# A change to a kernel

A Trainium2 kernel in raw Bass. Each change is traced through the code before it is run; then its result is given, and at the end why.

## The inputs

From the reference program:

~~~python
kernel_name = 'mk_recurrent_d1_jaxref_r8_22ec8c'
~~~

The reference program's inputs, by name, type and shape:

~~~text
L0_attn_x: float32 [4, 1024, 128]
L0_attn_Wqkv: float32 [384, 128]
L0_attn_Wout: float32 [128, 128]
L0_ffn_wqkv: float32 [2, 128, 1536]
L0_ffn_q_scale: float32 [2, 64]
L0_ffn_k_scale: float32 [2, 64]
L0_ffn_wo: float32 [2, 512, 128]
L0_ffn_ln_g: float32 [2, 128]
L0_ffn_ln_b: float32 [2, 128]
L0_ffn_w1: float32 [2, 128, 682]
L0_ffn_b1: float32 [2, 682]
L0_ffn_w2: float32 [2, 341, 128]
L0_ffn_b2: float32 [2, 128]
~~~

## The kernel

This version passes the check below. Parts that the changes do not touch are left out, as marked.

~~~python
from contextlib import ExitStack
import numpy as np
import concourse.bass as bass
from concourse import mybir
from concourse.alu_op_type import AluOpType as ALU
ACT = mybir.ActivationFunctionType
AX_X = mybir.AxisListType.X
F32 = mybir.dt.float32
F32R = mybir.dt.float32r
BF16 = mybir.dt.bfloat16
I32 = mybir.dt.int32
P = 128
BATCH, SEQ, DIM = 4, 1024, 128
TOKENS = BATCH * SEQ
TILES = TOKENS // P
TPB = SEQ // P
CHUNK = 512
CHUNKS = TOKENS // CHUNK
CPB = SEQ // CHUNK
TPC = CHUNK // P
ROW = SEQ + 1
DEPTH = 2
HEADS, HD, WIN = 8, 64, 64
INNER = HEADS * HD
HID = int(DIM * 4 * 2 / 3)
PARTS = [(c, min(P, HID - c)) for c in range(0, HID, P)]
NPART = len(PARTS)
AH, AHD, ABLK = 16, 8, 32
GROUPS, INGRP = 4, 4
BLKS = P // ABLK
VW = AHD + 1
NEG = -1e30
EPS = 1e-5
EXP_AND_LN = 6
def live(n, k, count):
    return not isinstance(n, int) or 0 <= n + k < count
def wait(eng, sem, value):
    if not isinstance(value, int) or value > 0:
        eng.wait_ge(sem, value)
def steps(first, last, step):
    for n in range(first, last + 1):
        step(n, n % 2)
def build(nc, a, out):
    with ExitStack() as ctx:
        def sb(name, shape, dt=F32):
            return ctx.enter_context(nc.sbuf_tensor(name, shape, dt))
        def sem(name):
            return ctx.enter_context(nc.semaphore(name))
        X = sb("X", [P, TOKENS])
        XS = [sb(f"XS{i}", [P, BATCH * ROW]) for i in range(2)]
        D = sb("D", [P, TOKENS])
        A_OUT = sb("A_OUT", [P, TOKENS])
# ... lines 53 to 55 left out
        mean_w = sb("mean_w", [P, P])
# ... lines 57 to 70 left out
        w1 = sb("w1", [P, 2, 2 * HID], F32R)
        w2 = sb("w2", [P, NPART, DIM])
        vecs = sb("vecs", [P, 3])
        b1 = sb("b1", [P, 2 * NPART])
        bias1 = sb("bias1", [P, 2 * NPART])
        scales = sb("scales", [P, 2, HD])
        split = sb("split", [P, 2, 2, CHUNK], F32R)
        sq = sb("sq", [P, 2, CHUNK])
        lnlog = sb("lnlog", [P, 2, CHUNK])
        tA = sb("tA", [P, CHUNK])
        tB = sb("tB", [P, CHUNK])
# ... lines 82 to 93 left out
        floor = sb("floor", [P, 3])
        centre_w = sb("centre_w", [P, P])
        amax = sb("amax", [P, 2, AH])
        nmax = sb("nmax", [P, 2, HEADS])
        rsum = sb("rsum", [P, 2, HEADS])
        rinv = sb("rinv", [P, 2, HEADS])
        prob = sb("prob", [P, 2, 2, CHUNK])
        pT = sb("pT", [P, 2, CHUNK])
# ... lines 102 to 108 stand in the diff
        qA, kR = XS[1], D
        qst, xst = kT[:, :, 0, 0:P], qT
# ... lines 111 to 116 stand in the diff
        ps = ctx.enter_context(nc.psum_tensor("ps", [P, 8, CHUNK], F32))
        const_in = sem("const_in")
        ltab_in = sem("ltab_in")
        lnx_in = [sem(f"lnx_in{i}") for i in range(CHUNKS // 2)]
        ident_in = sem("ident_in")
# ... lines 122 to 142 left out
        w1_made = sem("w1_made")
        bias_made = sem("bias_made")
        bias_mm = sem("bias_mm")
        ln_mean = sem("ln_mean")
        ln_centred = sem("ln_centred")
        ln_squared = sem("ln_squared")
# ... lines 149 to 154 stand in the diff
        ffn_lo = sem("ffn_lo")
        ffn_g = sem("ffn_g")
        ffn_a = sem("ffn_a")
        ffn_gelu = sem("ffn_gelu")
        ffn_hid = sem("ffn_hid")
        ffn_y = sem("ffn_y")
        x_new = sem("x_new")
# ... lines 162 to 186 left out
        l_v = sem("l_v")
# ... lines 188 to 209 left out
        l_exp = [sem("l_exp0"), sem("l_exp1")]
# ... lines 211 to 213 left out
        l_pTe = [sem("l_pTe0"), sem("l_pTe1")]
# ... lines 215 to 217 left out
        gate_x = sem("gate_x")
        gate_silu = sem("gate_silu")
        gate_mul = sem("gate_mul")
        gate_out = sem("gate_out")
        stored = sem("stored")
        block = ctx.enter_context(nc.Block())
        def x_before_local(L):
            return CHUNKS + L * (TILES + CHUNKS)
        def x_before_ffn(L):
# ... lines 227 to 232 stand in the diff
            return xs_before_local(L) + 32 * TILES
        def shifted(xs, j, width):
            per = SEQ // width
# ... lines 236 to 241 stand in the diff
        def _(sp):
            sp.dma_start(ident[:], a["ident"]).then_inc(ident_in, 16)
            for j in range(CHUNKS):
                sp.dma_start(part(D, j, CHUNK), part(a["xT"], j, CHUNK)).then_inc(lnx_in[j // 2], 16)
            loads = [(raw[:, 0:4 * P], a["awt"][:, 0:4 * P]), (mask_in, a["masks"]),
                     (hmask[:], a["hmask"]), (pmask[:], a["pmask"]), (arot[:], a["arot"]),
                     (awv[:], a["awt"][:, 4 * P:5 * P]), (awo[:], a["awo"])]
            for dst, src in loads:
                sp.dma_start(dst, src).then_inc(const_in, 16)
            sp.dma_start(ltab[:], a["ltab"]).then_inc(ltab_in, 16)
            def load_attn(L):
                sp.dma_start(raw[:], a["wqkv"][L]).then_inc(attn_in, 16)
                sp.dma_start(scales[:], a["scales"][L]).then_inc(attn_in, 16)
            def load_wo(L):
                sp.dma_start(wo[:], a["wo"][L].rearrange("(c p) n -> p c n", p=P)).then_inc(wo_in, 16)
            def load_ffn(L):
                sp.dma_start(raw1[:], a["w1"][L]).then_inc(ffn_in, 16)
                for c, (u, n) in enumerate(PARTS):
                    sp.dma_start(w2[0:n, c, :], a["w2"][L, u:u + n, :]).then_inc(ffn_in, 16)
                sp.dma_start(vecs[:], a["vecs"][L]).then_inc(ffn_in, 16)
                sp.dma_start(b1[:], a["b1"][L]).then_inc(ffn_in, 16)
# ... lines 263 to 280 left out
            for L in range(DEPTH):
# ... lines 282 to 296 left out
                def v_shifted(m):
                    if 0 <= m < TILES:
# ... lines 299 to 301 left out
                        sp.dma_start(VB[0:64, nxt, :], V[64:P, (base + m + 1) % 3, :]).then_inc(v_prev[nxt], 16)
# ... lines 303 to 310 left out
                if L == 0:
                    sp.wait_ge(zeros_made, 2)
                    sp.wait_ge(windows_zero, 1)
                    sp.dma_start(kT[:, 0, :, 0:WIN], kT[:, 1, :, P:P + WIN]).then_inc(k_prev[0], 16)
                    sp.dma_start(VB[0:64, 0, :], V[64:P, 0, :]).then_inc(v_prev[0], 16)
                steps(-0, TILES - 1 + 3, back)
                sp.wait_ge(x_new, x_before_ffn(L))
                sp.wait_ge(xs_dma, xs_before_ffn(L))
                if L + 1 < DEPTH:
                    load_wo(L + 1)
                    before = x_before_ffn(L) + 1
                    for done in range(before, before + CHUNKS):
                        copy_shifted(XS[0], done - before, CHUNK, done, xs_before_ffn(L) + 32 * (done - before))
# ... lines 324 to 336 stand in the diff
                return nc.tensor.matmul(o, l, r, start=start, stop=stop, skip_group_check=True)
            def mm3(o, l_hi, l_lo, r_hi, r_lo):
                mm(o, l_hi, r_hi, True, False)
                mm(o, l_hi, r_lo, False, False)
                return mm(o, l_lo, r_hi, False, True)
# ... lines 342 to 345 left out
            def centred(j):
                pe.wait_ge(lnx_in[j // 2], 32)
                wait(pe, x_new, j - 1)
                mm(ps[:, 4 + j % 2, :], centre_w[:], part(D, j, CHUNK)).then_inc(x_centred, 1)
            def variance(j):
                pe.wait_ge(x_squared, j + 1)
                wait(pe, x_log, j - 1)
                mm(ps[:, 6 + j % 2, :], mean_w[:], sq[:, j % 2, :]).then_inc(x_var, 1)
# ... lines 354 to 375 left out
            def a_tile(n, par):
                nxt = 1 - par
                if live(n, 1, TILES):
# ... lines 379 to 383 left out
                    for g in range(GROUPS):
                        for b in range(BLKS):
                            last = mm(ps[32 * b:32 * b + 32, g, 0:P],
# ... lines 387 to 393 left out
                if live(n, 0, TILES):
                    pe.wait_ge(a_exp, n + 1)
                    wait(pe, a_pTe, n)
                    for g in range(GROUPS):
                        last = turn(ps[:, 5, g * P:(g + 1) * P], pA[:, par, g * P:(g + 1) * P])
                    last.then_inc(a_pT, 1)
                if live(n, 1, TILES):
                    wait(pe, a_vexp, n + 1)
                    for b in range(BLKS):
                        last = mm(ps[:, 4, P * b:P * b + P], xst[:, nxt, b, :], awv[:])
# ... lines 404 to 418 left out
            def layer(L, tail):
# ... lines 420 to 473 left out
                def scores(m):
                    if 0 <= m < TILES:
# ... lines 476 to 491 left out
                        for s in range(4):
                            for w, grp in ((0, 0), (1, 1), (1, 0), (0, 1)):
                                last = mm(ps[half[w], 4 + grp, s * P:(s + 1) * P],
# ... lines 495 to 498 left out
                def probs_turned(m, grp):
                    if 0 <= m < TILES:
                        pe.wait_ge(l_prob[grp], base + m + 1)
                        wait(pe, l_pTe[1 - grp], base + m + grp)
                        for s in range(4):
                            last = turn(ps[:, 6, s * P:(s + 1) * P], prob[:, m % 2, grp, s * P:(s + 1) * P])
                        last.then_inc(l_pT[grp], 1)
                def output(m):
                    if 0 <= m < TILES:
# ... lines 508 to 516 left out
                        for c in range(4):
                            last = mm(ps[:, 3, 0:P], wo[:, c, :], oT[:, m % 2, c * P:(c + 1) * P], c == 0, c == 3)
                        last.then_inc(l_y, 1)
                def values_summed(m):
                    if 0 <= m < TILES:
# ... lines 522 to 528 left out
                        for s in range(4):
                            for w in range(2):
                                for grp in range(2):
                                    h = 2 * s + grp
                                    vv = (V[:, (base + m + 1) % 3] if w else VB[:, m % 2])[:, h * HD:(h + 1) * HD]
                                    last = mm(ps[64 * grp:64 * grp + 64, 7, s * P + 64 * w:s * P + 64 * w + 64],
                                              vv, pT[:, grp, s * P + 64 * w:s * P + 64 * w + 64])
                        last.then_inc(l_o, 1)
                def local(n, par):
                    q_projected(n + 3)
                    k_turned(n)
                    k_projected(n + 2)
                    probs_turned(n - 2, 1)
                    scores(n)
                    q_turned(n + 1)
                    v_projected(n + 1)
                    values_summed(n - 2)
                    output(n - 3)
                    probs_turned(n - 1, 0)
                def bias_products():
                    pe.wait_ge(l_exp[0], 4 * (base + TILES))
                    pe.wait_ge(ffn_in, 16 * N_FFN * (L + 1))
                    for c in range(2 * NPART):
                        u, n = PARTS[c % NPART]
                        u += (c // NPART) * HID
                        last = mm(ps[0:n, 4, c:c + 1], raw1[:, u:u + n], vecs[:, 1:2])
                    last.then_inc(bias_mm, 1)
                if L == 0:
                    pe.wait_ge(a_sub, TILES)
                    local(-3, 1)
                    a_tile(TILES - 1, 1)
                    a_tile(TILES, 0)
                    steps(-2, -2, local)
                else:
# ... lines 563 to 625 stand in the diff
        @block.scalar
        def _(act):
            def load_exp_and_ln():
                act.add_instruction(mybir.InstLoadActFuncSet(name=nc.get_next_instruction_name(),
                                                             engine=mybir.EngineType.Activation,
                                                             act_func_set_id=EXP_AND_LN))
            def squares(j):
                act.wait_ge(x_centred, j + 1)
                wait(act, x_var, j - 1)
                nc.scalar.activation(sq[:, j % 2, :], ps[:, 4 + j % 2, :], ACT.Square).then_inc(x_squared, 1)
            def log_variance(j):
                act.wait_ge(x_var, j + 1)
                nc.scalar.activation(logvar[:, j % 2, :], ps[:, 6 + j % 2, :], ACT.Ln, bias=floor[:, 2:3]).then_inc(x_log, 1)
            def inverse_std(j):
                act.wait_ge(x_log, j + 1)
                wait(act, x_new, j - 1)
                nc.scalar.activation(rstd_b[:, j % 2, :], logvar[:, j % 2, :], ACT.Exp, scale=-0.5).then_inc(x_rstd, 1)
            def high(j):
                act.wait_ge(x_new, j + 1)
                wait(act, a_qk_mm, 4 * (j - 1))
                nc.scalar.activation(split[:, j % 2, 0, :], part(X, j, CHUNK), ACT.Copy).then_inc(a_hi, 1)
# ... lines 647 to 688 left out
            for L in range(DEPTH):
# ... lines 690 to 710 left out
                def probs_copied(m, grp):
                    if 0 <= m < TILES:
                        act.wait_ge(l_pT[grp], base + m + 1)
                        wait(act, l_o, base + m)
                        nc.scalar.activation(pT[:, grp, :], ps[:, 6, :], ACT.Copy).then_inc(l_pTe[grp], 1)
                def o_copied(m):
                    if 0 <= m < TILES:
                        act.wait_ge(l_o, base + m + 1)
                        wait(act, l_y, base + m - 1)
                        nc.scalar.activation(oT[:, m % 2, :], ps[:, 7, :], ACT.Copy).then_inc(l_oe, 1)
# ... lines 721 to 725 left out
                def norm_log(m):
                    if 0 <= m < TILES:
                        act.wait_ge(l_floor, base + m + 1)
                        nc.scalar.activation(lognt[:, 1, :], lognt[:, 0, :], ACT.Ln,
                                             bias=floor[:, 1:2]).then_inc(l_log, 1)
# ... lines 731 to 736 left out
                def exponentials(m, grp):
                    if 0 <= m < TILES:
                        act.wait_ge(l_max[grp], base + m + 1)
                        for s in range(4):
                            col = slice(grp * 4 + s, grp * 4 + s + 1)
                            nc.scalar.activation(prob[:, m % 2, grp, s * P:(s + 1) * P],
                                                 ps[:, 4 + grp, s * P:(s + 1) * P], ACT.Exp, bias=nmax[:, m % 2, col],
                                                 accum_out=rsum[:, m % 2, col]).then_inc(l_exp[grp], 1)
                def local(n, par):
                    k_squared(n + 2)
                    probs_copied(n - 2, 1)
                    q_squared(n + 3)
                    norm_floor(n + 2)
                    q_copied(n + 1)
                    norm_log(n + 2)
                    norm_inverse(n + 2)
                    exponentials(n, 0)
                    exponentials(n, 1)
                    probs_copied(n - 1, 0)
                    k_copied(n + 1)
                    o_copied(n - 2)
                if L > 0:
# ... lines 759 to 814 stand in the diff
            def centre(base, j, src, bank):
                dve.wait_ge(ln_mean, base + j + 1)
                v.tensor_tensor(part(D, j, CHUNK), src, ps[:, bank, :], ALU.subtract).then_inc(ln_centred, 1)
            dve.wait_ge(ones_made, 1)
            v.memset(floor[:, 0:1], -1e-24)
            v.memset(floor[:, 1:2], 1e-24)
            v.memset(floor[:, 2:3], EPS)
            v.tensor_scalar(mean_w[:], ones[:], 1.0 / DIM, None, ALU.mult).then_inc(mean_made, 1)
            dve.wait_ge(ident_in, 16)
            dve.wait_ge(mean_made, 1)
            v.tensor_tensor(centre_w[:], ident[:], mean_w[:], ALU.subtract).then_inc(const_made, 1)
            v.tensor_copy(ident_bf[:], ident[:])
            def clear_first(xs):
                for b in range(BATCH):
                    last = v.memset(xs[64:P, b * ROW:b * ROW + 1], 0.0)
                last.then_inc(zeros_made, 1)
# ... lines 831 to 862 left out
            def a_tile(n, par):
# ... lines 864 to 879 left out
                if live(n, 0, TILES):
# ... lines 881 to 885 left out
                    v.tensor_tensor(oA[:, par, :].rearrange("p (h c) -> p h c", h=AH), o[:, :, 0:AHD],
                                    rinvA[:, par, :].unsqueeze(2).broadcast_to([P, AH, AHD]), ALU.mult).then_inc(a_on, 1)
            def attn_tables(L, i):
                dve.wait_ge(ltab_in, 16)
                dve.wait_ge(attn_in, 32 * (L + 1))
                sc = scales[:, i, :].unsqueeze(1).broadcast_to([P, TPB, HD])
                tab, rot = [t.rearrange("p i (n d) -> p i n d", d=HD) for t in (ltab, lrot)]
                v.tensor_tensor(rot[:, 2 * i], tab[:, 2 * i], sc, ALU.mult)
                for half in range(2):
                    d, o = slice(32 * half, 32 * half + 32), slice(32 - 32 * half, 64 - 32 * half)
                    v.tensor_tensor(rot[:, 2 * i + 1, :, d], tab[:, 2 * i + 1, :, d], sc[:, :, o], ALU.mult)
            def attn_hi(L):
                v.tensor_copy(wqkv[:, 0, :], raw[:]).then_inc(wqkv_hi, 1)
            def attn_lo(L):
                dve.wait_ge(wqkv_hi, 1 + L)
                v.tensor_tensor(wqkv[:, 1, :], raw[:], wqkv[:, 0, :].bitcast(F32), ALU.subtract).then_inc(wqkv_made, 1)
            steps(-1, 6, a_tile)
            attn_tables(0, 0)
            steps(7, 12, a_tile)
            attn_tables(0, 1)
            steps(13, 18, a_tile)
            attn_hi(0)
# ... lines 908 to 916 stand in the diff
            def ffn_bias(L):
                dve.wait_ge(bias_mm, 1 + L)
                n_last = PARTS[-1][1]
                full = lambda t: t.rearrange("p (s c) -> p s c", s=2)[:, :, 0:NPART - 1]
                rest = lambda t: t.rearrange("p (s c) -> p s c", s=2)[0:n_last, :, NPART - 1:NPART]
                v.tensor_tensor(full(bias1[:]), full(ps[:, 4, 0:2 * NPART]), full(b1[:]), ALU.add)
                v.tensor_tensor(rest(bias1[:]), rest(ps[:, 4, 0:2 * NPART]), rest(b1[:]), ALU.add).then_inc(bias_made, 1)
            def layer(L, tail):
                dve.wait_ge(wqkv_made, 1 + L)
                base = L * TILES
                def row8(tab, m, off, width):
                    return lrot[:, tab, bass.ds((m % TPB) * HD + off, width)].unsqueeze(1).broadcast_to([P, HEADS, width])
                def input_high(m):
                    if 0 <= m < TILES:
                        if L and m and m % TPC == 0:
                            dve.wait_ge(xs_dma, xs_before_ffn(L - 1) + 32 * (m // TPC + 1))
                        if L and m == TPC:
                            dve.wait_ge(ffn_a, NPART * L * CHUNKS)
                        wait(dve, l_v, base + m - 2 * TPC + 1)
                        v.tensor_copy(split[:, (m // TPC) % 2, 0, bass.ds((m % TPC) * P, P)],
                                      shifted(XS[0], m, P)).then_inc(split_hi, 1)
                def input_low(m):
                    if 0 <= m < TILES:
                        slot, cols = (m // TPC) % 2, bass.ds((m % TPC) * P, P)
# ... lines 941 to 943 left out
                def v_copied(m):
                    if 0 <= m < TILES:
                        dve.wait_ge(l_v, base + m + 1)
                        wait(dve, l_o, base + m - 2)
                        if base + m >= 2:
                            dve.wait_ge(v_prev[m % 2], 32 * ((base + m - 2) // 2 + 1))
                        v.tensor_copy(V[:, (base + m + 1) % 3, :], ps[:, 2, :]).then_inc(l_ve, 1)
# ... lines 951 to 984 left out
                def maxima(m, grp):
                    if 0 <= m < TILES:
                        dve.wait_ge(l_score[grp], base + m + 1)
                        v.tensor_reduce(nmax[:, m % 2, 4 * grp:4 * grp + 4],
                                        ps[:, 4 + grp, :].rearrange("p (s k) -> p s k", s=4),
                                        AX_X, ALU.max, negate=True).then_inc(l_max[grp], 1)
                def inverse_sums(m, grp):
                    if 0 <= m < TILES:
                        dve.wait_ge(l_exp[grp], 4 * (base + m + 1))
                        v.reciprocal(rinv[:, m % 2, 4 * grp:4 * grp + 4],
                                     rsum[:, m % 2, 4 * grp:4 * grp + 4]).then_inc(l_rinv[grp], 1)
                def added_to_x(m):
                    if 0 <= m < TILES:
                        dve.wait_ge(l_y, base + m + 1)
                        x = part(X, m, P)
                        v.tensor_tensor(x, x, ps[:, 3, 0:P], ALU.add).then_inc(x_new, 1)
                def local(n, par):
                    inverse_sums(n - 2, 1)
                    input_high(n + 5)
                    inverse_sums(n - 1, 0)
                    v_copied(n)
                    q_rotated(n + 2)
                    input_low(n + 5)
                    q_summed(n + 2)
                    k_summed(n + 2)
                    maxima(n, 0)
                    maxima(n, 1)
                    q_sin(n + 3)
                    q_cos(n + 3)
                    k_scaled(n + 2)
                    added_to_x(n - 3)
                if L == 0:
                    dve.wait_ge(xs_dma, xs_before_local(0))
                    steps(-5, -4, local)
                    a_tile(TILES - 1, 1)
                    steps(-3, -1, local)
                    dve.wait_ge(a_done, TILES)
                    clear_first(XS[1])
                else:
                    dve.wait_ge(xs_dma, xs_before_ffn(L - 1) + 32)
                    steps(-5, -4, local)
                    tail(CHUNKS, 0)
                    local(-3, 1)
                    local(-2, 0)
# ... lines 1029 to 1102 stand in the diff
        @block.gpsimd
        def _(pool):
            g = nc.gpsimd
            g.memset(ones[:], 1.0).then_inc(ones_made, 1)
            g.memset(V[:, 0, :], 0.0)
            g.memset(kT[:, 1, :, P:P + WIN], 0.0).then_inc(windows_zero, 1)
            pool.wait_ge(const_in, 16 * N_CONST)
            for s in range(2):
                last = g.tensor_copy(vexp[:, s, :].rearrange("p (b h c) -> p b h c", h=INGRP, c=VW)[:, :, :, AHD],
                                     pmask[:].unsqueeze(1).broadcast_to([P, BLKS * GROUPS, INGRP]))
            last.then_inc(vones_made, 1)
            def a_project(j, par):
                if live(j, 0, CHUNKS):
                    for i, (dst, s, t) in enumerate(((qA, tA, tB), (kR, kA, kB))):
                        pool.wait_ge(a_tab, 4 * j + 2 * i + 2)
                        g.tensor_tensor(part(dst, j, CHUNK), s[:], t[:], ALU.add).then_inc(a_rot, 1)
# ... lines 1119 to 1129 left out
            for L in range(DEPTH):
# ... lines 1131 to 1151 left out
                def k_sin(m):
                    if 0 <= m < TILES:
                        pool.wait_ge(l_kn, base + m + 1)
                        wait(pool, l_kr, base + m)
                        g.tensor_tensor(hd(kB[:])[:, :, 0:32], hd(kn[:])[:, :, 32:64], row8(3, m, 0, 32), ALU.mult)
                        g.tensor_tensor(hd(kB[:])[:, :, 32:64], hd(kn[:])[:, :, 0:32], row8(3, m, 32, 32),
                                        ALU.mult).then_inc(l_km, 1)
                def k_rotated(m):
                    if 0 <= m < TILES:
                        pool.wait_ge(l_km, base + m + 1)
                        wait(pool, l_trk, base + m - 1)
                        g.tensor_tensor(kr[:, m % 2, :], kA[:], kB[:], ALU.add).then_inc(l_kr, 1)
                def local(n, par):
                    k_cos(n + 2)
                    k_sin(n + 2)
                    normalised(n, 0)
# ... lines 1168 to 1174 stand in the diff
    c["ident"] = np.eye(P, dtype=f)
    i = np.arange(P) % WIN
    k = np.arange(2 * WIN)
    ok = np.where(k[None] < WIN, k[None] >= i[:, None], k[None] - WIN <= i[:, None])
    first = ok & (k[None] >= WIN)
    local = [np.tile(np.where(m, 0, NEG), (1, 4)) for m in (first, ok)]
    i, k = np.arange(P) % ABLK, np.arange(ABLK)
    c["masks"] = np.concatenate(local + [np.tile(np.where(k[None] <= i[:, None], 0, NEG), (1, INGRP))], 1).astype(f)
# ... lines 1183 to 1189 left out
    half = np.arange(0, HD, 2, dtype=f)
# ... lines 1191 to 1231 left out
~~~

## The check

Each version is built for the chip and then run in the instruction-level simulator with its race detector on. The run must end, and the outputs must be finite and agree with the reference within bounds. A version can fail by a data race, a semaphore race, a deadlock, NaN or inf, wrong values, a read of memory that it has not written, or a refusal by the build. The simulator fills memory that was never written with NaN and refuses most reads of bytes that still belong to an earlier tile. The race detector takes semaphore waits and drains, with what follows from them, as order. Queue order serves between TensorE's matmuls and transposes, except in the row-tile case below; on another engine it does not order a compute instruction's write after an earlier compute instruction's read, whatever the distance. It also counts as data races, when nothing orders them, two engines on one PSUM bank and 32-partition quadrant, reads included; two matmuls from different row tiles of one tiling mode into one bank and quadrant; and two Pool instructions in which different Q7 cores both read or both write the same 16 partitions, the cores being counted from each operand's start partition. A wait on an engine's compute instruction covers its earlier compute instructions. Most reads of SBUF or PSUM bytes last written under another tensor's name are refused, padding included.

## Change 1, to the kernel above

~~~diff
--- before.py
+++ after.py
@@ -102,7 +102,6 @@
         oT = sb("oT", [P, 2, CHUNK])
         mask_in = A_OUT[:, 0:2 * CHUNK + P]
         gel = (kA, kB, kn)
-        hid = prob[:].rearrange("p a b t -> p (a b) t")
         rstd = qr
         x_in = XS[0]
         logvar, rstd_b = oT, kr
@@ -111,6 +110,7 @@
         kexp = prob[:, 0]
         pA = prob[:, 1]
         vexp = sb("vexp", [P, 2, BLKS * GROUPS * INGRP * VW])
+        hidx = vexp[:, :, 0:CHUNK]
         rinvA = sb("rinvA", [P, 2, AH])
         oA = sb("oA", [P, 2, P])
         oAT = sb("oAT", [P, 2, P])
@@ -149,6 +149,8 @@
         ln_var = sem("ln_var")
         ln_rstd = sem("ln_rstd")
         ln_log = sem("ln_log")
+        gate_pool = sem("gate_pool")
+        gate_first = sem("gate_first")
         ln_scaled = sem("ln_scaled")
         xs_dma = sem("xs_dma")
         ffn_hi = sem("ffn_hi")
@@ -227,6 +229,7 @@
             return x_before_local(L) + TILES
         N_CONST = 7
         N_FFN = 3 + NPART
+        GATE_POOL = 5
         def xs_before_local(L):
             return 32 * (CHUNKS + L * (TILES + CHUNKS))
         def xs_before_ffn(L):
@@ -236,6 +239,8 @@
             return xs[:, bass.ds((j // per) * ROW + (j % per) * width, width)]
         def part(t, j, width):
             return t[:, bass.ds(j * width, width)]
+        def hid(j, c):
+            return prob[:, j % 2, c, :] if c < 2 else hidx[:, j % 2, :]
         def hd(ap):
             return ap.rearrange("p (h d) -> p h d", h=HEADS)
         @block.sync
@@ -324,13 +329,21 @@
                     load_ffn(L + 1)
             for half in range(2):
                 sp.dma_start(part(x_in, half, TOKENS // 2), part(a["xT"], half, TOKENS // 2)).then_inc(gate_x, 16)
-            for j in range(CHUNKS):
+            for j in range(CHUNKS - 1):
                 col, made = held(j * CHUNK), held(j + 1)
-                sp.wait_ge(gate_out, made)
+                if j < GATE_POOL:
+                    sp.wait_ge(gate_first, made)
+                else:
+                    sp.wait_ge(gate_out, j - GATE_POOL + 1)
                 sp.dma_start(out[:, bass.ds(col, CHUNK)], x_in[:, bass.ds(col, CHUNK)]).then_inc(stored, 16)
+            half = CHUNK // 2
+            for h in range(2):
+                sp.wait_ge(gate_out, CHUNKS - 1 - GATE_POOL + h + 1)
+                cols = bass.ds((CHUNKS - 1) * CHUNK + h * half, half)
+                sp.dma_start(out[:, cols], x_in[:, cols]).then_inc(stored, 16)
             sp.wait_ge(k_prev[0], 16 * (TILES * DEPTH // 2 + 1))
             sp.wait_ge(v_prev[0], 32 * TILES * DEPTH // 2 + 16)
-            sp.wait_ge(stored, 16 * CHUNKS)
+            sp.wait_ge(stored, 16 * (CHUNKS + 1))
         @block.tensor
         def _(pe):
             def mm(o, l, r, start=True, stop=True):
@@ -563,63 +576,77 @@
                     steps(-3, -2, local)
                     tail(CHUNKS, 0)
                 local(-1, 1)
-                steps(0, TILES - 2, local)
+                steps(0, TILES - 3, local)
                 fb, nb = L * CHUNKS, L * CHUNKS
-                def mean(j, bank):
+                def mean(j):
                     pe.wait_ge(xs_dma, xs_before_local(L) + 32 * TPC * (j + 1))
-                    mm(ps[:, bank, :], mean_w[:], shifted(XS[1], j, CHUNK)).then_inc(ln_mean, 1)
-                def variance(j, bank, slot):
+                    wait(pe, ln_log, nb + j)
+                    mm(ps[:, 0, :], mean_w[:], shifted(XS[1], j, CHUNK)).then_inc(ln_mean, 1)
+                def variance(j):
                     pe.wait_ge(ln_squared, nb + j + 1)
-                    mm(ps[:, bank, :], mean_w[:], sq[:, slot, :]).then_inc(ln_var, 1)
+                    mm(ps[:, 0, :], mean_w[:], sq[:, j % 2, :]).then_inc(ln_var, 1)
+                def up(j, c):
+                    u, n = PARTS[c]
+                    for side, off in ((0, HID), (1, 0)):
+                        if side == 0:
+                            wait(pe, ffn_gelu, NPART * (fb + j - 1) + c + 1)
+                        else:
+                            wait(pe, ffn_hid, NPART * (fb + j - 1) + c + 1)
+                        w = slice(off + u, off + u + n)
+                        mm3(ps[0:n, 1 + 2 * c + side, :], w1[:, 0, w], w1[:, 1, w], split[:, j % 2, 0, :],
+                            split[:, j % 2, 1, :]).then_inc(ffn_a if side else ffn_g, 1)
+                def down(j, cols=slice(0, CHUNK), bank=7):
+                    wait(pe, x_new, x_before_ffn(L) + j)
+                    if bank == 0:
+                        pe.wait_ge(ln_log, nb + CHUNKS)
+                    for c, (u, n) in enumerate(PARTS):
+                        pe.wait_ge(ffn_hid, NPART * (fb + j) + c + 1)
+                        last = mm(ps[:, bank, cols], w2[0:n, c, :], hid(j, c)[0:n, cols], c == 0, c == NPART - 1)
+                    last.then_inc(ffn_y, 1)
+                def ffn(j):
+                    if j + 2 < CHUNKS:
+                        mean(j + 2)
+                    pe.wait_ge(ffn_lo, fb + j + 1)
+                    up(j, 0)
+                    if j + 2 < CHUNKS:
+                        variance(j + 2)
+                    down(j - 1)
+                    up(j, 1)
+                    up(j, 2)
                 pe.wait_ge(l_qm, base + TILES)
                 pe.wait_ge(l_sqq, base + TILES)
+                mean(0)
+                local(TILES - 2, 0)
+                variance(0)
+                local(TILES - 1, 1)
+                mean(1)
+                local(TILES, 0)
+                variance(1)
+                bias_products()
                 pe.wait_ge(l_kn, base + TILES)
-                mean(0, 0)
-                mean(1, 1)
-                local(TILES - 1, 1)
-                variance(0, 0, 0)
-                variance(1, 1, 1)
                 pe.wait_ge(l_ve, base + TILES)
-                mean(2, 2)
-                local(TILES, 0)
-                bias_products()
+                pe.wait_ge(w1_made, 1 + L)
+                pe.wait_ge(ffn_lo, fb + 1)
+                up(0, 0)
                 local(TILES + 1, 1)
+                mean(2)
                 local(TILES + 2, 0)
-                variance(2, 2, 0)
-                def ffn(j, par):
-                    def up(c):
-                        if live(j, 0, CHUNKS):
-                            u, n = PARTS[c]
-                            for side, off in ((0, HID), (1, 0)):
-                                if side == 0:
-                                    wait(pe, ffn_gelu, NPART * (fb + j - 1) + c + 1)
-                                else:
-                                    wait(pe, ffn_hid, NPART * (fb + j - 1) + c + 1)
-                                w = slice(off + u, off + u + n)
-                                mm3(ps[0:n, 1 + 2 * c + side, :], w1[:, 0, w], w1[:, 1, w], split[:, par, 0, :],
-                                    split[:, par, 1, :]).then_inc(ffn_a if side else ffn_g, 1)
-                    if live(j, 3, CHUNKS):
-                        pe.wait_ge(ln_log, nb + j + 3)
-                        mean(j + 3, 0)
-                    if live(j, 0, CHUNKS):
-                        pe.wait_ge(w1_made, 1 + L)
-                        pe.wait_ge(ffn_lo, fb + j + 1)
-                    up(0)
-                    up(1)
-                    if live(j, 3, CHUNKS):
-                        variance(j + 3, 0, 1 - par)
-                    up(2)
-                    if live(j, -1, CHUNKS):
-                        wait(pe, x_new, (x_before_ffn(L) + j - 1) if not isinstance(j, int) or j > 1 else 0)
-                        for c, (u, n) in enumerate(PARTS):
-                            pe.wait_ge(ffn_hid, NPART * (fb + j - 1) + c + 1)
-                            last = mm(ps[:, 7, :], w2[0:n, c, :], hid[0:n, c, :], c == 0, c == NPART - 1)
-                        last.then_inc(ffn_y, 1)
                 pe.wait_ge(x_new, x_before_ffn(L))
-                pe.wait_ge(ln_log, nb + 3)
                 pe.wait_ge(bias_made, 1 + L)
-                steps(0, CHUNKS - 1 if L + 1 < DEPTH else CHUNKS, ffn)
-                return ffn
+                up(0, 1)
+                variance(2)
+                pe.wait_ge(l_exp[1], 4 * (base + TILES))
+                pe.wait_ge(l_pTe[0], base + TILES)
+                pe.wait_ge(l_pTe[1], base + TILES)
+                up(0, 2)
+                for j in range(1, CHUNKS):
+                    ffn(j)
+                if L + 1 == DEPTH:
+                    for h in range(2):
+                        down(CHUNKS - 1, slice(h * CHUNK // 2, (h + 1) * CHUNK // 2), (7, 0)[h])
+                def last_down(j, par):
+                    down(CHUNKS - 1)
+                return last_down
             tail = None
             for L in range(DEPTH):
                 tail = layer(L, tail)
@@ -759,56 +786,73 @@
                     load_exp_and_ln()
                 if L == 0:
                     a_tile(TILES, 0)
-                steps(-3, TILES - 2, local)
+                steps(-3, TILES - 3, local)
                 fb, nb = L * CHUNKS, L * CHUNKS
-                def squares(j, slot):
+                def squares(j):
                     act.wait_ge(ln_centred, nb + j + 1)
                     wait(act, ln_var, nb + j - 1)
-                    nc.scalar.activation(sq[:, slot, :], part(D, j, CHUNK), ACT.Square).then_inc(ln_squared, 1)
-                def inverse_deviation(j, bank):
+                    nc.scalar.activation(sq[:, j % 2, :], part(D, j, CHUNK), ACT.Square).then_inc(ln_squared, 1)
+                def inverse_deviation(j):
                     act.wait_ge(ln_var, nb + j + 1)
                     wait(act, ln_rstd, nb + j - 1)
-                    nc.scalar.activation(lnlog[:, j % 2, :], ps[:, bank, :], ACT.Ln, bias=floor[:, 2:3]).then_inc(ln_log, 1)
+                    nc.scalar.activation(lnlog[:, j % 2, :], ps[:, 0, :], ACT.Ln, bias=floor[:, 2:3]).then_inc(ln_log, 1)
                     act.wait_ge(ln_log, nb + j + 1)
                     wait(act, ln_scaled, nb + j - 1)
                     nc.scalar.activation(rstd[:, j % 2, :], lnlog[:, j % 2, :], ACT.Exp, scale=-0.5).then_inc(ln_rstd, 1)
-                def ffn(j, par):
-                    if live(j, 3, CHUNKS):
-                        squares(j + 3, 1 - par)
-                    if live(j, 0, CHUNKS):
-                        for c, (u, n) in enumerate(PARTS):
-                            if c == 2 and live(j, 3, CHUNKS):
-                                load_exp_and_ln()
-                                inverse_deviation(j + 3, 0)
-                            act.wait_ge(ffn_g, NPART * (fb + j) + c + 1)
-                            wait(act, ffn_hid, NPART * (fb + j - 1) + c + 1)
-                            nc.scalar.activation(gel[c][0:n, :], ps[0:n, 1 + 2 * c, :], ACT.Gelu,
-                                                 bias=bias1[0:n, NPART + c:NPART + c + 1]).then_inc(ffn_gelu, 1)
-                    if live(j, 2, CHUNKS):
-                        act.wait_ge(ln_scaled, fb + j + 3)
-                        wait(act, ffn_a, NPART * (fb + j + 1))
-                        nc.scalar.activation(split[:, par, 0, :], tA[:], ACT.Copy).then_inc(ffn_hi, 1)
-                    if L + 1 == DEPTH and live(j, -3, CHUNKS):
-                        act.wait_ge(x_new, x_before_ffn(L) + j - 2)
-                        x = part(X, j - 3, CHUNK)
-                        nc.scalar.activation(x, x, ACT.Silu).then_inc(gate_silu, 1)
-                squares(0, 0)
-                squares(1, 1)
-                local(TILES - 1, 1)
-                local(TILES, 0)
-                squares(2, 0)
-                local(TILES + 1, 1)
+                def gelu(j, c):
+                    u, n = PARTS[c]
+                    act.wait_ge(ffn_g, NPART * (fb + j) + c + 1)
+                    wait(act, ffn_hid, NPART * (fb + j - 1) + c + 1)
+                    nc.scalar.activation(gel[c][0:n, :], ps[0:n, 1 + 2 * c, :], ACT.Gelu,
+                                         bias=bias1[0:n, NPART + c:NPART + c + 1]).then_inc(ffn_gelu, 1)
+                def ffn(j):
+                    if j + 2 < CHUNKS:
+                        squares(j + 2)
+                    gelu(j, 0)
+                    if j + 2 < CHUNKS:
+                        load_exp_and_ln()
+                        inverse_deviation(j + 2)
+                    gelu(j, 1)
+                    gelu(j, 2)
+                def silu(j, cols):
+                    x = X[:, bass.ds(j * CHUNK + cols.start, cols.stop - cols.start)]
+                    nc.scalar.activation(x, x, ACT.Silu).then_inc(gate_silu, 1)
+                squares(0)
+                local(TILES - 2, 0)
+                probs_copied(TILES - 3, 1)
                 act.wait_ge(l_trq, base + TILES)
-                for j in range(3):
-                    inverse_deviation(j, j)
-                for j, t in enumerate((tA, tB)):
-                    act.wait_ge(ln_scaled, fb + j + 1)
-                    nc.scalar.activation(split[:, j, 0, :], t[:], ACT.Copy).then_inc(ffn_hi, 1)
+                inverse_deviation(0)
+                exponentials(TILES - 1, 0)
+                exponentials(TILES - 1, 1)
+                probs_copied(TILES - 2, 0)
+                o_copied(TILES - 3)
+                probs_copied(TILES - 2, 1)
+                squares(1)
+                probs_copied(TILES - 1, 0)
+                o_copied(TILES - 2)
+                inverse_deviation(1)
                 act.wait_ge(bias_made, 1 + L)
-                if L + 1 < DEPTH:
-                    steps(0, CHUNKS - 1, ffn)
-                else:
-                    steps(0, CHUNKS + 2, ffn)
+                gelu(0, 0)
+                probs_copied(TILES - 1, 1)
+                o_copied(TILES - 1)
+                squares(2)
+                load_exp_and_ln()
+                inverse_deviation(2)
+                gelu(0, 1)
+                gelu(0, 2)
+                for j in range(1, CHUNKS):
+                    ffn(j)
+                    if L + 1 == DEPTH and j == CHUNKS - 2:
+                        for k in range(GATE_POOL):
+                            act.wait_ge(x_new, x_before_ffn(L) + k + 1)
+                            silu(k, slice(0, CHUNK))
+                if L + 1 == DEPTH:
+                    for k in range(GATE_POOL, CHUNKS - 1):
+                        act.wait_ge(x_new, x_before_ffn(L) + k + 1)
+                        silu(k, slice(0, CHUNK))
+                    for h in range(2):
+                        act.wait_ge(x_new, x_before_ffn(L) + CHUNKS + h)
+                        silu(CHUNKS - 1, slice(h * CHUNK // 2, (h + 1) * CHUNK // 2))
         @block.vector
         def _(dve):
             v = nc.vector
@@ -908,9 +952,10 @@
             steps(19, 22, a_tile)
             attn_lo(0)
             steps(23, TILES - 2, a_tile)
-            def ffn_weights(L):
+            def ffn_weights_hi(L):
                 dve.wait_ge(ffn_in, 16 * N_FFN * (L + 1))
                 v.tensor_scalar(w1[:, 0, :], raw1[:], vecs[:, 0:1], None, ALU.mult).then_inc(w1_hi, 1)
+            def ffn_weights_lo(L):
                 dve.wait_ge(w1_hi, 1 + L)
                 v.scalar_tensor_tensor(w1[:, 1, :], raw1[:], vecs[:, 0:1], w1[:, 0, :].bitcast(F32), ALU.mult,
                                        ALU.subtract).then_inc(w1_made, 1)
@@ -1029,74 +1074,89 @@
                     tail(CHUNKS + 1, 1)
                     local(-1, 1)
                     dve.wait_ge(xs_dma, xs_before_local(L))
-                steps(0, TILES - 2, local)
+                steps(0, 19, local)
+                ffn_weights_hi(L)
+                local(20, 0)
+                ffn_weights_lo(L)
+                steps(21, TILES - 3, local)
                 fb, nb = L * CHUNKS, L * CHUNKS
                 gate = L + 1 == DEPTH
-                def lows(j, slot, t):
-                    dve.wait_ge(ln_scaled, fb + j + 1)
-                    dve.wait_ge(ffn_hi, fb + j + 1)
-                    v.tensor_tensor(split[:, slot, 1, :], t[:], split[:, slot, 0, :].bitcast(F32),
-                                    ALU.subtract).then_inc(ffn_lo, 1)
-                def ffn(j, par):
-                    def hidden(c):
-                        if live(j, -1, CHUNKS):
-                            u, n = PARTS[c]
-                            dve.wait_ge(ffn_gelu, NPART * (fb + j - 1) + c + 1)
-                            dve.wait_ge(ffn_a, NPART * (fb + j - 1) + c + 1)
-                            v.scalar_tensor_tensor(hid[0:n, c, :], ps[0:n, 2 + 2 * c, :], bias1[0:n, c:c + 1],
-                                                   gel[c][0:n, :], ALU.add, ALU.mult).then_inc(ffn_hid, 1)
-                    wait(dve, ffn_y, (fb + j - 1) if live(j, -1, CHUNKS) else 0)
-                    hidden(0)
-                    if live(j, 3, CHUNKS):
-                        centre(nb, j + 3, shifted(XS[1], j + 3, CHUNK), 0)
-                    hidden(1)
-                    hidden(2)
-                    if live(j, -2, CHUNKS):
-                        dve.wait_ge(ffn_y, fb + j - 1)
-                        x = part(X, j - 2, CHUNK)
-                        v.scalar_tensor_tensor(x, ps[:, 7, :], vecs[:, 2:3], x, ALU.add, ALU.add).then_inc(x_new, 1)
-                    if live(j, 2, CHUNKS):
-                        dve.wait_ge(ln_rstd, nb + j + 3)
-                        wait(dve, ffn_hi, fb + j + 2)
-                        wait(dve, ffn_lo, fb + j + 2)
-                        v.tensor_tensor(tA[:], part(D, j + 2, CHUNK), rstd[:, par, :], ALU.mult).then_inc(ln_scaled, 1)
-                        lows(j + 2, par, tA)
-                    if gate and live(j, -4, CHUNKS):
-                        dve.wait_ge(gate_silu, j - 3)
-                        s, x = part(A_OUT, j - 4, CHUNK), part(x_in, j - 4, CHUNK)
-                        v.tensor_tensor(s, s, part(X, j - 4, CHUNK), ALU.mult).then_inc(gate_mul, 1)
-                        dve.wait_ge(gate_mul, j - 3)
-                        dve.wait_ge(gate_x, 32)
-                        v.tensor_tensor(x, x, s, ALU.add).then_inc(gate_out, 1)
-                centre(nb, 0, shifted(XS[1], 0, CHUNK), 0)
-                centre(nb, 1, shifted(XS[1], 1, CHUNK), 1)
-                local(TILES - 1, 1)
-                local(TILES, 0)
-                ffn_weights(L)
-                centre(nb, 2, shifted(XS[1], 2, CHUNK), 2)
+                def norm_centre(j):
+                    centre(nb, j, shifted(XS[1], j, CHUNK), 0)
+                def scaled(j):
+                    dve.wait_ge(ln_rstd, nb + j + 1)
+                    wait(dve, ffn_lo, fb + j - 1)
+                    v.tensor_tensor((tA, tB)[j % 2][:], part(D, j, CHUNK), rstd[:, j % 2, :], ALU.mult).then_inc(ln_scaled, 1)
+                def hidden(j, c):
+                    u, n = PARTS[c]
+                    wait(dve, ffn_y, (fb + j - 1) if j > 1 else 0)
+                    dve.wait_ge(ffn_gelu, NPART * (fb + j) + c + 1)
+                    dve.wait_ge(ffn_a, NPART * (fb + j) + c + 1)
+                    v.scalar_tensor_tensor(hid(j, c)[0:n, :], ps[0:n, 2 + 2 * c, :], bias1[0:n, c:c + 1],
+                                           gel[c][0:n, :], ALU.add, ALU.mult).then_inc(ffn_hid, 1)
+                def summed(j, cols=slice(0, CHUNK), bank=7, made=0):
+                    dve.wait_ge(ffn_y, fb + j + made + 1)
+                    x = X[:, bass.ds(j * CHUNK + cols.start, cols.stop - cols.start)]
+                    v.scalar_tensor_tensor(x, ps[:, bank, cols], vecs[:, 2:3], x, ALU.add, ALU.add).then_inc(x_new, 1)
+                def gated(j, cols, count):
+                    span = bass.ds(j * CHUNK + cols.start, cols.stop - cols.start)
+                    dve.wait_ge(gate_silu, count + 1)
+                    v.tensor_tensor(A_OUT[:, span], A_OUT[:, span], X[:, span], ALU.mult).then_inc(gate_mul, 1)
+                    dve.wait_ge(gate_mul, count - GATE_POOL + 1)
+                    dve.wait_ge(gate_x, 32)
+                    v.tensor_tensor(x_in[:, span], x_in[:, span], A_OUT[:, span], ALU.add).then_inc(gate_out, 1)
+                def ffn(j):
+                    if j + 2 < CHUNKS:
+                        norm_centre(j + 2)
+                    hidden(j, 0)
+                    summed(j - 1)
+                    if j + 2 < CHUNKS:
+                        scaled(j + 2)
+                    hidden(j, 1)
+                    hidden(j, 2)
+                norm_centre(0)
+                local(TILES - 2, 0)
+                inverse_sums(TILES - 3, 1)
+                inverse_sums(TILES - 2, 0)
+                inverse_sums(TILES - 2, 1)
+                v_copied(TILES - 1)
+                maxima(TILES - 1, 0)
+                maxima(TILES - 1, 1)
+                scaled(0)
+                added_to_x(TILES - 4)
+                inverse_sums(TILES - 1, 0)
+                norm_centre(1)
+                inverse_sums(TILES - 1, 1)
+                added_to_x(TILES - 3)
                 ffn_bias(L)
-                local(TILES + 1, 1)
-                def scaled(j, t):
-                    dve.wait_ge(ln_rstd, nb + j + 1)
-                    v.tensor_tensor(t[:], part(D, j, CHUNK), rstd[:, j, :], ALU.mult).then_inc(ln_scaled, 1)
-                local(TILES + 2, 0)
-                scaled(0, tA)
-                scaled(1, tB)
-                lows(0, 0, tA)
-                lows(1, 1, tB)
-                dve.wait_ge(bias_made, 1 + L)
-                if L + 1 < DEPTH:
-                    steps(0, CHUNKS - 3, ffn)
-                    attn_tables(L + 1, 0)
-                    attn_tables(L + 1, 1)
-                    ffn(CHUNKS - 2, 0)
-                    attn_hi(L + 1)
-                    attn_lo(L + 1)
-                    ffn(CHUNKS - 1, 1)
-                else:
-                    for j in range(CHUNKS + 4):
-                        ffn(j, j % 2)
-                return ffn
+                scaled(1)
+                hidden(0, 0)
+                added_to_x(TILES - 2)
+                norm_centre(2)
+                added_to_x(TILES - 1)
+                scaled(2)
+                hidden(0, 1)
+                hidden(0, 2)
+                for j in range(1, CHUNKS):
+                    if not gate and j == CHUNKS - 3:
+                        attn_tables(L + 1, 0)
+                        attn_tables(L + 1, 1)
+                    if not gate and j == CHUNKS - 2:
+                        attn_hi(L + 1)
+                        attn_lo(L + 1)
+                    ffn(j)
+                if gate:
+                    for k in range(GATE_POOL, CHUNKS - 2):
+                        gated(k, slice(0, CHUNK), k)
+                    gated(CHUNKS - 2, slice(0, CHUNK), CHUNKS - 2)
+                    for h in range(2):
+                        cols = slice(h * CHUNK // 2, (h + 1) * CHUNK // 2)
+                        summed(CHUNKS - 1, cols, (7, 0)[h], h)
+                        gated(CHUNKS - 1, cols, CHUNKS - 1 + h)
+                def tail(j, par):
+                    if j == CHUNKS + 1:
+                        summed(CHUNKS - 1)
+                return tail
             tail = None
             for L in range(DEPTH):
                 tail = layer(L, tail)
@@ -1168,7 +1228,28 @@
                     k_rotated(n + 2)
                     normalised(n, 1)
                     q_scaled(n + 3)
-                steps(-3, TILES - 1 + 0, local)
+                steps(-3, TILES - 1, local)
+                fb = L * CHUNKS
+                def norm_high(j):
+                    pool.wait_ge(ln_scaled, fb + j + 1)
+                    wait(pool, ffn_a, (NPART * (fb + j - 1)) if j > 1 else 0)
+                    g.tensor_copy(split[:, j % 2, 0, :], (tA, tB)[j % 2][:]).then_inc(ffn_hi, 1)
+                def norm_low(j):
+                    pool.wait_ge(ffn_hi, fb + j + 1)
+                    g.tensor_tensor(split[:, j % 2, 1, :], (tA, tB)[j % 2][:], split[:, j % 2, 0, :].bitcast(F32),
+                                    ALU.subtract).then_inc(ffn_lo, 1)
+                pool.wait_ge(l_v, base + TILES)
+                for j in range(CHUNKS):
+                    norm_high(j)
+                    norm_low(j)
+                if L + 1 == DEPTH:
+                    pool.wait_ge(gate_x, 32)
+                    for j in range(GATE_POOL):
+                        s, x = part(A_OUT, j, CHUNK), part(x_in, j, CHUNK)
+                        pool.wait_ge(gate_silu, j + 1)
+                        g.tensor_tensor(s, s, part(X, j, CHUNK), ALU.mult).then_inc(gate_pool, 1)
+                        pool.wait_ge(gate_pool, j + 1)
+                        g.tensor_tensor(x, x, s, ALU.add).then_inc(gate_first, 1)
 def shape_constants():
     f = np.float32
     c = {}
~~~

### Trace

1. Hunks in order.
- `hid` becomes `hid(j, c)`: `prob[:, j % 2, c, :]` for c < 2, else `hidx = vexp[:, :, 0:CHUNK]`, slot j % 2.
- New semaphores `gate_pool`, `gate_first`; `GATE_POOL = 5`.
- SP: seven chunk stores plus two halves; final `stored` target 144.
- PE: mean and variance all in bank 0; `up` in banks 1 to 6; `down` in bank 7 (bank 0 for the last half); `up(0, 0)` moves inside the attention tail.
- ACT: `split` copies removed; tail unrolled; `silu` regrouped.
- DVE: `w1` made at steps 19 and 20; `lows` removed; `scaled` alternates `tA`, `tB`.
- Pool: `norm_high`, `norm_low`, and the gate for chunks 0 to 4.

2. Constants: TILES 32, CHUNKS 8, HID 341, NPART 3, `x_before_ffn(0)` = 40. `vexp` rows hold 4·4·4·9 = 576 floats, so 512 fits. `hidx` and `hid` are views under the names `vexp` and `prob`; `hidden` writes them before `down` reads them, through `ffn_hid`. Pool's new operands are all SBUF and start at partition 0. Pool writes the F32R `split`; the Trainium skill does not say whether GpSimd may. DVE writes F32R `w1` in printed code.

3. Bank 0, layer 0. `mean(j)` waits `ln_log >= j`, so the Ln read of variance j-1 is finished. DVE `centre` waits `ln_mean`; ACT `squares` waits `ln_centred`; `variance` waits `ln_squared`, which puts it after the centre read; Ln waits `ln_var`. The chain is serial for j = 0, 3 and 7. `down(7, ..., bank=0)` in layer 1 waits `ln_log >= 16`, the final count.

4. `up(0, 0)` writes banks 1 and 2 before `local(33)`. Bank 2's attention reader is `v_copied`, covered by `pe.wait_ge(l_ve, base + TILES)`; `l_kn >= 32` precedes it too. The attention uses of banks 0 and 1 are in lines left out. `up(0, 1)` writes bank 3 after `x_new >= 40` (`added_to_x(31)`) and bank 4 after `bias_made`. `up(0, 2)` writes banks 5 and 6 after `l_exp[1] >= 128` and both `l_pTe >= 32`. DVE `maxima(31, 1)` precedes those exponentials through `l_max`. `bias_products` writes bank 4 after `l_exp[0] >= 128`.

5. Does `hidden(0, 0)` overwrite `prob[:, 0, 0]` too early? That is tile 30, group 0. `probs_turned(30, 0)` runs in PE `local(31)`, ahead of `up(0, 0)`, and `ffn_a >= 1` covers earlier PE instructions. `hidden(0, 1)` writes tile 30 group 1, turned in `local(32)`, before `up(0, 1)`. Slot 1 (tile 31) is last turned in `local(33)`, before `up(1, 0)`. For j = 4, `ffn_y >= 3` means `down(2)` has read slot 0. In layer 1, j = 0 and 1 have no `ffn_y` wait, but `last_down` of layer 0 precedes `up` on PE.

6. Is `bias1` ordered for `hidden(0, 0)`, now that DVE's `bias_made` wait is gone? ACT waits `bias_made` before `gelu(0, 0)`, and `hidden` waits `ffn_gelu >= 1`: order follows by chain. `gel[0] = kA` was last read by Pool `k_rotated(31)`, which precedes `norm_low(0)`; `ffn_lo >= 1` gates `up(0, 0)`, then `ffn_g` gates the gelu. The same chain frees `kB` and `kn`.

7. `tA`, `tB`, `split`. `scaled(j)` waits `ffn_lo >= j - 1`: j = 2 needs `norm_low(0)`, the last reader of `tA`. `norm_high(j)` waits `ffn_a >= 3(j - 1)`: j = 2 needs 3, all of chunk 0's ups; j = 7 needs 18. For j = 0 and 1, `l_v >= 32` covers PE's attention reads of `split`. `norm_low` waits `ffn_hi`. The next layer's `input_high(0)` writes slot 0 after `hidden(7, c)` waited `ffn_a` = 24, hence after `norm_low(7)`. Local attention's use of `tA`/`tB` is left out; ACT's `l_trq >= 32` wait stands ahead of `ln_rstd`.

8. Were attention steps dropped by the unrolling? ACT replaces `local(31..33)`: needed are `probs_copied` (29,1), (30,0), (30,1), (31,0), (31,1), `exponentials(31, ·)`, `o_copied` 29 to 31; all are listed. `k_copied(32)` and the rest are out of range. DVE: `inverse_sums` (29,1) to (31,1), `v_copied(31)`, `maxima(31, ·)`, `added_to_x` 28 to 31; all present once.

9. Can the tail deadlock? DVE `inverse_sums(30, 1)` needs `exponentials(30, 1)` from ACT `local(30)`, which needs DVE `maxima(30)`, earlier. ACT then does `probs_copied(29, 1)` from PE `local(31)`, `inverse_deviation(0)` from `variance(0)` before it, and `exponentials(31)` after DVE `maxima(31)`, which needs `scores(31)`. PE `mean(1)` needs `ln_log >= 1`, met. PE `local(32)` needs `l_pTe[0] >= 31` and `probs_copied(30, 1)`, both ahead of `squares(1)`; `norm_centre(1)` follows `inverse_sums(31, 0)`, met. `added_to_x(29)` needs `output(29)` in `local(32)`, after `o_copied(29)`. `up(0, 0)` needs Pool's `norm_low(0)`, after `normalised(31, 1)` and `inverse_sums(31, 1)`, which DVE reaches without `up`. `gelu(0, 0)` needs `ffn_bias`, after `bias_products`, before `up(0, 0)`. PE `local(33)` needs `probs_copied(31, 1)`, right after that gelu. `squares(2)` needs `norm_centre(2)` after `added_to_x(30)` (`output(30)`, `local(33)`) and `mean(2)`. `output(31)` needs `o_copied(31)`, ahead of `squares(2)`. `added_to_x(31)` releases `up(0, 1)`; `variance(2)` releases `scaled(2)`, then `hidden(0, 1)`. No cycle forms.

10. Steady state, j = 3: PE `mean(5)`, `up(3,0)`, `variance(5)`, `down(2)`; `down(2)` waits `x_new >= 42` (`summed(1)`, freeing bank 7) and `ffn_hid` 7 to 9. `summed(2)` waits `ffn_y >= 3`. `down(0)` waits 40, by which `o_copied(31)` has read bank 7 through `l_y`. `sq`, `lnlog`, `rstd` slots are held by `ln_var`, `ln_rstd`, `ln_scaled >= j - 1`. In layer 1, `last_down` waits `x_new >= 47` and `summed(7)` `ffn_y >= 8`; bank 7's next attention write comes after `probs_copied`, downstream of DVE `maxima(0)`, which follows the tail.

11. Activation tables: `exponentials` no longer follow a gelu; `inverse_deviation(2)` and later ones have `load_exp_and_ln()` in front. The Trainium skill, "ScalarE: Activation LUTs", states that the back end places a load before any activation needing one, which serves Gelu and Silu.

12. Gate, layer 1, `x_before_ffn(1)` = 80. After ACT `ffn(6)`, silu 0 to 4 need `x_new` 81 to 85, from `summed(4)` in DVE `ffn(5)`. Silu 5, 6 need 86, 87. Halves need 88 and 89. `gated(5)` waits `gate_silu >= 6`, `gate_mul >= 1`; halves reach `gate_silu` 9, `gate_mul` 4, `gate_out` 4. SP waits `gate_first` 1 to 5, `gate_out` 1, 2, then 3, 4: matching. Each semaphore has one incrementing engine. The first half writes bank 7 after `x_new >= 87`, the second goes to bank 0, so `summed` of half 0 does not collide. `gate_x >= 32` guards both engines' `x_in` access; nine stores give 144.

13. `ffn_weights_hi(1)` overwrites `w1` after layer 0's ups, covered by `ffn_a` = 24. It waits `ffn_in`; the printed `load_ffn(L + 1)` issues before the next layer's SP steps, and its wait plus the layer-0 load position are left out.

14. No printed line yields a fault. The riskiest new access is `up(0, 0)` into banks 1 and 2 during the attention tail, closed by `pe.wait_ge(l_kn, base + TILES)` and `pe.wait_ge(l_ve, base + TILES)`. Remaining exposure lies in Pool's F32R write and the omitted attention lines. The version should pass.

Verdict before the run: it passes the check (chance of passing: 66 in 100).

### Result

The version passed the check. It also gave the right result on a Trainium2 chip.

## Why change 1 passed

A near version failed with a data race:

~~~text
PsumBankConflict: PSUM bank conflict (core 0): DVE READ(ps) and the earlier PE WRITE(ps) both use PSUM bank 7, partitions 0-31, and nothing orders them: the earlier instruction is PE instruction #6127 and engine DVE is only synchronized with PE instructions through #6124.
Prior Instruction I-9556 :  PE Matmult wait:S[ffn_hid]>=48 out=[dt.float32@ps_set+3840:[[4096, 128], [1, 256]]] in=[dt.float32@vexp_set+832:[[1152, 85], [1, 256]], dt.float32@w2_set+256:[[384, 85], [1, 128]]] start_tensor_calc=False stop_tensor_calc=True tile_size=(128, 128) tile_position=(0, 0)  update:S[ffn_y]++1
[cut]
~~~

From that version to this one:

~~~diff
--- before.py
+++ after.py
@@ -596,9 +596,11 @@
                         mm3(ps[0:n, 1 + 2 * c + side, :], w1[:, 0, w], w1[:, 1, w], split[:, j % 2, 0, :],
                             split[:, j % 2, 1, :]).then_inc(ffn_a if side else ffn_g, 1)
-                def down(j, cols=slice(0, CHUNK)):
+                def down(j, cols=slice(0, CHUNK), bank=7):
                     wait(pe, x_new, x_before_ffn(L) + j)
+                    if bank == 0:
+                        pe.wait_ge(ln_log, nb + CHUNKS)
                     for c, (u, n) in enumerate(PARTS):
                         pe.wait_ge(ffn_hid, NPART * (fb + j) + c + 1)
-                        last = mm(ps[:, 7, cols], w2[0:n, c, :], hid(j, c)[0:n, cols], c == 0, c == NPART - 1)
+                        last = mm(ps[:, bank, cols], w2[0:n, c, :], hid(j, c)[0:n, cols], c == 0, c == NPART - 1)
                     last.then_inc(ffn_y, 1)
                 def ffn(j):
@@ -642,5 +644,5 @@
                 if L + 1 == DEPTH:
                     for h in range(2):
-                        down(CHUNKS - 1, slice(h * CHUNK // 2, (h + 1) * CHUNK // 2))
+                        down(CHUNKS - 1, slice(h * CHUNK // 2, (h + 1) * CHUNK // 2), (7, 0)[h])
                 def last_down(j, par):
                     down(CHUNKS - 1)
@@ -1093,8 +1095,8 @@
                     v.scalar_tensor_tensor(hid(j, c)[0:n, :], ps[0:n, 2 + 2 * c, :], bias1[0:n, c:c + 1],
                                            gel[c][0:n, :], ALU.add, ALU.mult).then_inc(ffn_hid, 1)
-                def summed(j, cols=slice(0, CHUNK), made=0):
+                def summed(j, cols=slice(0, CHUNK), bank=7, made=0):
                     dve.wait_ge(ffn_y, fb + j + made + 1)
                     x = X[:, bass.ds(j * CHUNK + cols.start, cols.stop - cols.start)]
-                    v.scalar_tensor_tensor(x, ps[:, 7, cols], vecs[:, 2:3], x, ALU.add, ALU.add).then_inc(x_new, 1)
+                    v.scalar_tensor_tensor(x, ps[:, bank, cols], vecs[:, 2:3], x, ALU.add, ALU.add).then_inc(x_new, 1)
                 def gated(j, cols, count):
                     span = bass.ds(j * CHUNK + cols.start, cols.stop - cols.start)
@@ -1150,5 +1152,5 @@
                     for h in range(2):
                         cols = slice(h * CHUNK // 2, (h + 1) * CHUNK // 2)
-                        summed(CHUNKS - 1, cols, h)
+                        summed(CHUNKS - 1, cols, (7, 0)[h], h)
                         gated(CHUNKS - 1, cols, CHUNKS - 1 + h)
                 def tail(j, par):
~~~

The most fragile place is the split of the last chunk in layer 1. `down(CHUNKS - 1, ...)` runs twice on PE, and DVE `summed` for half 0 waits only `ffn_y >= 16`, which covers the first half's matmuls and nothing after them. The message reports two engines on one bank and quadrant with nothing ordering them; the Trainium skill, "PSUM — Partial Sum Buffer", states that such a pair collides even on disjoint columns.

In the near version both halves used bank 7. The message's PE write lands at `ps_set+3840` = 7·512 + 256, the second half's last matmul (`ffn_hid >= 48`, operand `vexp`, i.e. `hid(7, 2)`). DVE was synchronized only through #6124, three PE instructions before #6127, as many as one half's `down` has matmuls. The DVE read is cut from the message; in the printed code the only DVE read of bank 7 at that point is `summed` of half 0.

Here `(7, 0)[h]` sends half 1 to bank 0 in both `down` and `summed`. `pe.wait_ge(ln_log, nb + CHUNKS)` (16) orders that write after the last Ln read of bank 0; the chain through `ffn_gelu` and `ffn_hid` already gives that order, since `inverse_deviation(7)` precedes `gelu(5, 1)` on ACT, and no version without that wait is shown. In the earlier kernel chunk 7 was one whole `down`, so no later bank-7 write followed the one DVE waited on.

The trace in hindsight. The forecast was right. Step 12 decided it: "the second goes to bank 0, so `summed` of half 0 does not collide"; step 3's `ln_log >= 16` repeats an order that the chain already gives. Step 14 ranked `up(0, 0)` as riskiest, while the near version broke at the bank-7 halves. Step 11's "`exponentials` no longer follow a gelu" is false: layer 1's follow layer 0's `gelu(7, 2)`, covered by `load_exp_and_ln()` under `if L > 0`. The result settles Pool's F32R write to `split` (step 2): it built and ran right on the chip. Steps 4, 7 and 13 rested partly on left-out lines.

To carry over. When a matmul output is split into column halves so that DVE can read the first half early, check that the second half goes to another PSUM bank (or waits for that read), and that the new bank's last reader is waited for.
